# A change to a kernel

A Trainium2 kernel in Tile for eight cores. Each change is traced through the code before it is run; then its result is given, and at the end why.

## The inputs

From the reference program:

~~~python
kernel_name = 'mk_seq_preln_d2_jaxref_r8_dfd815'
~~~

The reference program's inputs, by name, type and shape, before any split over the cores:

~~~text
L0_attn_x: bfloat16 [1, 2048, 128]
L0_attn_Wq: bfloat16 [16, 128]
L0_attn_bq: bfloat16 [16]
L0_attn_Wk: bfloat16 [16, 128]
L0_attn_bk: bfloat16 [16]
L0_attn_Wv: bfloat16 [128, 128]
L0_attn_bv: bfloat16 [128]
L0_attn_gamma: bfloat16 [1]
L0_ffn_gate_w: bfloat16 [128, 64]
L0_ffn_gate_bias: bfloat16 [64]
L0_ffn_all_gate_proj: bfloat16 [64, 128, 96]
L0_ffn_all_up_proj: bfloat16 [64, 128, 96]
L0_ffn_all_down_proj: bfloat16 [64, 96, 128]
L0_ffn_sh_gate: bfloat16 [128, 192]
L0_ffn_sh_up: bfloat16 [128, 192]
L0_ffn_sh_down: bfloat16 [192, 128]
L1_attn_W_off: bfloat16 [128, 64]
L1_attn_b_off: bfloat16 [64]
L1_attn_W_attn: bfloat16 [128, 32]
L1_attn_b_attn: bfloat16 [32]
L1_attn_W_out: bfloat16 [128, 128]
L1_attn_b_out: bfloat16 [128]
L1_ffn_gate_w: bfloat16 [8, 128]
L1_ffn_gate_up_proj: bfloat16 [8, 1024, 128]
L1_ffn_down_proj: bfloat16 [8, 128, 512]
~~~

## The kernel

This version passes the check below.

~~~python
import concourse.bass as bass
from concourse import mybir
F32 = mybir.dt.float32
F32R = mybir.dt.float32r
BF16 = mybir.dt.bfloat16
FP16 = mybir.dt.float16
I32 = mybir.dt.int32
AF = mybir.ActivationFunctionType
ALU = mybir.AluOpType
AX = mybir.AxisListType
ET = mybir.EngineType
EPS = 1e-5
def input_shard_spec():
    return {}
def kernel(tc, ins, outs):
    nc = tc.nc
    out = outs[0]
    V, S, T, G = nc.vector, nc.scalar, nc.tensor, nc.gpsimd
    x = ins["L0_attn_x"]
    with (
        tc.sbuf_pool(name="const", bufs=1) as cp,
        tc.sbuf_pool(name="work", bufs=2) as wp,
        tc.sbuf_pool(name="small", bufs=2) as sp,
        tc.psum_pool(name="ps", bufs=1) as pp,
        tc.manual_schedule(engines={ET.PE, ET.Activation, ET.DVE, ET.Pool, ET.SP}),
    ):
        def big(shape=None):
            return pp.tile(shape or [128, 2, 512], F32, tag="big", bufs=3, name="big")
        def sm(shape, dt=F32):
            return pp.tile(shape, dt, tag="sm", bufs=2, name="sm")
        S.preload_act_table_set("natural_log_exp_and_others")
        pid = S.partition_id()
        xT = cp.tile([128, 1, 2048], BF16, name="xT")
        nc.sync.dma_start_transpose(xT[:], x[0, :, :])
        xo = cp.tile([128, 2, 128], BF16, name="xo")
        S.dma_start(out=xo[:], in_=x[0, bass.ds(pid * 256, 256), :].rearrange("(a p) d -> p a d", p=128))
        wqk = cp.tile([16, 2, 128], BF16, name="wqk")
        nc.sync.dma_start(out=wqk[:, 1, :], in_=ins["L0_attn_Wk"][:, :])
        nc.sync.dma_start(out=wqk[:, 0, :], in_=ins["L0_attn_Wq"][:, :])
        bqk = cp.tile([16, 2], BF16, name="bqk")
        nc.sync.dma_start(out=bqk[:, 1:2], in_=ins["L0_attn_bk"][:].unsqueeze(1))
        nc.sync.dma_start(out=bqk[:, 0:1], in_=ins["L0_attn_bq"][:].unsqueeze(1))
        wv = cp.tile([128, 128], BF16, name="wv")
        S.dma_start(out=wv[:], in_=ins["L0_attn_Wv"][:, :])
        oneb = cp.tile([128, 128], BF16, name="oneb")
        V.memset(oneb[:], 1.0)
        pw = sm([128, 128])
        for _ in range(33):
            T.matmul(pw[:], oneb[:], oneb[:], start=True, stop=True)
        ones32 = cp.tile([128, 128], F32, name="ones32")
        G.memset(ones32[:], 1.0)
        id32 = cp.tile([128, 128], F32, name="id32")
        G.affine_select(id32[:], ones32[:], [[-1, 128]], ALU.is_equal, 0.0, base=0, channel_multiplier=1)
        wT = cp.tile([128, 2, 4, 32], BF16, name="wT")
        G.memset(wT[:], 0.0)
        rep = cp.tile([16, 4, 32], BF16, name="rep")
        G.memset(rep[:], 0.0)
        kz = cp.tile([128, 4, 512], BF16, name="kz")
        G.memset(kz[:], 0.0)
        Va = cp.tile([128, 16, 8, 17], BF16, name="Va")
        G.memset(Va[:, :, :, 16:17], 1.0)
        bvb = cp.tile([128, 128], BF16, name="bvb")
        G.dma_start(out=bvb[:], in_=ins["L0_attn_bv"][:].partition_broadcast(128))
        gam = cp.tile([128, 1], BF16, name="gam")
        G.dma_start(out=gam[:], in_=ins["L0_attn_gamma"][:].partition_broadcast(128))
        gwb = cp.tile([128, 64], BF16, name="gwb")
        G.dma_start(out=gwb[:], in_=ins["L0_ffn_gate_w"][:, :])
        gbb = cp.tile([128, 64], BF16, name="gbb")
        G.dma_start(out=gbb[:], in_=ins["L0_ffn_gate_bias"][:].partition_broadcast(128))
        onec = cp.tile([128, 128], BF16, name="onec")
        V.memset(onec[:], 1.0 / 128)
        epst = cp.tile([128, 1], F32, name="epst")
        V.memset(epst[:], EPS)
        neg4 = cp.tile([1, 128], BF16, name="neg4")
        V.memset(neg4[:], -4.0)
        cmat = cp.tile([128, 128], BF16, name="cmat")
        V.tensor_scalar(cmat[:], id32[:], -1.0 / 128, None, ALU.add)
        idb = cp.tile([128, 128], BF16, name="idb")
        V.tensor_copy(idb[:], id32[:])
        V.tensor_copy(rep[:, :, 0:16], id32[0:16, 0:16].unsqueeze(1).broadcast_to([16, 4, 16]))
        idh = cp.tile([128, 128], FP16, name="idh")
        V.tensor_scalar(idh[:], id32[:], 4.0, None, ALU.mult)
        hmask = cp.tile([128, 8], F32, name="hmask")
        V.tensor_reduce(hmask[:], id32[:].rearrange("p (c a b) -> p a c b", c=4, b=2)[:, 0:8], AX.XY, ALU.add)
        sq = wp.tile([128, 2048], BF16, name="sq", tag="A", bufs=1)
        sqo = cp.tile([128, 256], BF16, name="sqo")
        xoT = cp.tile([128, 256], BF16, name="xoT")
        wqkc = cp.tile([16, 2, 128], BF16, name="wqkc")
        xcs = [sm([128, 512]), sm([128, 512]), big(), big()]
        bo = big()
        for c in range(4):
            xc = xcs[c][:] if c < 2 else xcs[c][:, 0, :]
            T.matmul(xc, cmat[:], xT[:, 0, c * 512:(c + 1) * 512], start=True, stop=True)
            S.activation(sq[:, c * 512:(c + 1) * 512], xc, AF.Square)
        pt = sm([128, 256], BF16)
        for hf in range(2):
            T.transpose(pt[:, hf * 128:(hf + 1) * 128], xo[:, hf, :], idb[:])
        V.tensor_copy(xoT[:], pt[:])
        T.matmul(bo[:, 0, 0:256], cmat[:], xoT[:], start=True, stop=True)
        S.activation(sqo[:], bo[:, 0, 0:256], AF.Square)
        kv = big()
        sc = 0.2 / 2 ** 0.5
        ws = sp.tile([16, 2], F32, name="ws")
        V.tensor_reduce(ws[:], wqk[:], AX.X, ALU.add)
        V.tensor_scalar(ws[:], ws[:], 1.0 / 128, None, ALU.mult)
        V.tensor_scalar(wqkc[:, 0, :], wqk[:, 0, :], ws[:, 0:1], sc, ALU.subtract, ALU.mult)
        V.tensor_scalar(wqkc[:, 1, :], wqk[:, 1, :], ws[:, 1:2], None, ALU.subtract)
        pt = sm([128, 2, 16], BF16)
        T.transpose(pt[:, 0, :], wqkc[:, 0, :], idb[0:16, 0:16])
        T.transpose(pt[:, 1, :], wqkc[:, 1, :], idb[0:16, 0:16])
        V.tensor_copy(wT[:, :, :, 0:16], pt[:].unsqueeze(2).broadcast_to([128, 2, 4, 16]))
        pb = sm([128, 2])
        T.matmul(pb[:], rep[:].rearrange("p a b -> p (a b)"), bqk[:], start=True, stop=True)
        bqk32 = cp.tile([128, 2], F32, name="bqk32")
        V.tensor_scalar(bqk32[:, 0:1], pb[:, 0:1], sc, None, ALU.mult)
        V.tensor_copy(bqk32[:, 1:2], pb[:, 1:2])
        for c in range(4):
            T.matmul(kv[32 * c:32 * c + 32, 0, :], onec[:, 0:32], sq[:, c * 512:(c + 1) * 512], start=True, stop=True, tile_position=(0, 32 * c))
        for c in range(4):
            T.matmul(kv[32 * c:32 * c + 32, 1, :], wT[:, 1, 0, :], xT[:, 0, c * 512:(c + 1) * 512], start=True, stop=True, tile_position=(0, 32 * c))
        lnk = wp.tile([128, 512], F32, name="lnk", tag="hid", bufs=4)
        S.activation(lnk[:], kv[:, 0, :], AF.Ln, bias=epst[:])
        S.activation(lnk[:], lnk[:], AF.Exp, scale=-0.5)
        bo2 = sm([128, 256])
        T.matmul(bo2[:], onec[:], sqo[:], start=True, stop=True)
        T.matmul(bo[:, 1, 0:256], wT[:, 0].rearrange("p a b -> p (a b)"), xoT[:], start=True, stop=True)
        lno = wp.tile([128, 256], F32, name="lno", tag="hid", bufs=4)
        S.activation(lno[:], bo2[:], AF.Ln, bias=epst[:])
        S.activation(lno[:], lno[:], AF.Exp, scale=-0.5)
        kf = wp.tile([128, 512], F32, name="kf", tag="hid", bufs=4)
        V.tensor_tensor(kf[:], kv[:, 1, :], lnk[:], ALU.mult)
        for c in range(4):
            rs = slice(32 * c, 32 * c + 16)
            if c in (1, 3):
                S.activation(kz[rs, c, :], kf[rs, :], AF.Identity, bias=bqk32[rs, 1:2])
            else:
                V.tensor_scalar(kz[rs, c, :], kf[rs, :], bqk32[rs, 1:2], None, ALU.add)
        qf = wp.tile([128, 256], F32, name="qf", tag="hid", bufs=4)
        V.tensor_tensor(qf[:], bo[:, 1, 0:256], lno[:], ALU.mult)
        qT = cp.tile([128, 256], BF16, name="qT")
        V.tensor_scalar(qT[:], qf[:], bqk32[:, 0:1], None, ALU.add)
        qz = cp.tile([128, 8, 256], BF16, name="qz")
        for h in range(8):
            V.tensor_scalar(qz[:, h, 0:128], qT[:, 0:128], hmask[:, h:h + 1], None, ALU.mult)
        Cq = cp.tile([128, 8, 256], BF16, name="Cq")
        PATH_A = {0, 1, 2}
        tiles = [(hf, nt) for hf in range(2) for nt in range(16)]
        st_ = {}
        def score(i):
            hf, nt = tiles[i]
            s = big()
            st_[i] = [s, None, None]
            c, j = divmod(nt, 4)
            for b in range(2):
                T.matmul(s[:, b, :], kz[:, c, j * 128:(j + 1) * 128], qz[:, 4 * b:4 * b + 4, hf * 128:(hf + 1) * 128], start=True, stop=True)
        def relu(i):
            hf, nt = tiles[i]
            s = st_[i][0]
            r = wp.tile([128, 2, 512], FP16, name="relu", tag="t2k", bufs=3)
            st_[i][1] = r
            if i in PATH_A:
                S.activation(r[:], s[:], AF.Relu)
            else:
                V.scalar_tensor_tensor(r[:].rearrange("p a (h m) -> p (a h) m", m=128), s[:].rearrange("p a (h m) -> p (a h) m", m=128), 0.0, Cq[:, :, hf * 128:(hf + 1) * 128], ALU.max, ALU.subtract)
        def pre():
            for i in range(3):
                score(i)
            for i in range(3):
                relu(i)
        kab = sp.tile([128, 1], F32, name="kab")
        V.tensor_reduce(kab[:], kf[:], AX.X, ALU.max, apply_absolute_value=True)
        qa = cp.tile([16, 256], BF16, name="qa")
        V.scalar_tensor_tensor(qa[:], qT[0:16], -1.0, qT[0:16], ALU.mult, ALU.max)
        bka = sp.tile([16, 1], F32, name="bka")
        V.scalar_tensor_tensor(bka[:], bqk32[0:16, 1:2], -1.0, bqk32[0:16, 1:2], ALU.mult, ALU.max)
        pre()
        pk = sm([1, 128])
        T.transpose(pk[:], kab[:], id32[:])
        kr = sp.tile([1, 32], F32, name="kr")
        V.tensor_reduce(kr[:], pk[:].rearrange("p (c r) -> p r c", c=4), AX.X, ALU.max)
        pk2 = sm([16, 1])
        T.matmul(pk2[:], kr[:, 0:16], ones32[0:1, 0:1], start=True, stop=True)
        kmx = sp.tile([16, 1], F32, name="kmx")
        V.tensor_scalar(kmx[:], pk2[:], bka[:], 1.25 * 1.02, ALU.add, ALU.mult)
        hk = cp.tile([16, 8, 128], BF16, name="hk")
        V.tensor_scalar(hk[:], hmask[0:16, :].unsqueeze(2).broadcast_to([16, 8, 128]), kmx[:], None, ALU.mult)
        def shift(hf):
            ms = slice(hf * 128, (hf + 1) * 128)
            for k in range(2):
                b = sm([128, 4, 128])
                for h in range(4):
                    T.matmul(b[:, h, :], hk[:, 4 * k + h, :], qa[:, ms], start=(h == 0), stop=(h == 3), skip_group_check=True)
                V.tensor_scalar(Cq[:, 4 * k:4 * k + 4, ms], b[:], -18.75, 13.0, ALU.add, ALU.max)
                yield
        def q_second():
            for h in range(8):
                V.tensor_scalar(qz[:, h, 128:256], qT[:, 128:256], hmask[:, h:h + 1], None, ALU.mult)
                if h % 2:
                    yield
        wvc = cp.tile([128, 128], BF16, name="wvc")
        wvT = cp.tile([128, 128], BF16, name="wvT")
        wvs = sp.tile([128, 1], F32, name="wvs")
        rc = cp.tile([128, 16], F32, name="rc")
        def values_prep():
            V.tensor_reduce(wvs[:], wv[:], AX.X, ALU.add)
            V.tensor_scalar(wvs[:], wvs[:], 1.0 / 128, None, ALU.mult)
            V.tensor_scalar(wvc[:], wv[:], wvs[:], None, ALU.subtract)
            pt = sm([128, 128], BF16)
            T.transpose(pt[:], wvc[:], idb[:])
            V.tensor_copy(wvT[:], pt[:])
            pv = sm([128, 16])
            for j in range(16):
                T.matmul(pv[:, j:j + 1], sq[:, j * 128:(j + 1) * 128], onec[:, 0:1], start=(j == 0), stop=(j == 15), skip_group_check=True)
            S.activation(rc[:], pv[:], AF.Ln, bias=epst[:])
            S.activation(rc[:], rc[:], AF.Exp, scale=-0.5)
        def values(c):
            vr = sm([128, 4, 8, 16])
            for j in range(4):
                n = c * 4 + j
                T.matmul(vr[:, j].rearrange("p a b -> p (a b)"), xT[:, 0, n * 128:(n + 1) * 128], wvT[:], start=(j == 0), stop=(j == 3), skip_group_check=True)
            V.tensor_tensor(Va[:, c * 4:(c + 1) * 4, :, 0:16], vr[:], rc[:, c * 4:(c + 1) * 4].unsqueeze(2).unsqueeze(3).broadcast_to([128, 4, 8, 16]), ALU.mult)
        Wg = cp.tile([128, 6144], BF16, name="Wg")
        Wu = cp.tile([128, 6144], BF16, name="Wu")
        Wd = cp.tile([128, 48, 128], BF16, name="Wd")
        shg = cp.tile([128, 192], BF16, name="shg")
        shu = cp.tile([128, 192], BF16, name="shu")
        shd = cp.tile([96, 2, 128], BF16, name="shd")
        def weight_loads():
            q = nc.sync
            q.dma_start(out=shg[:], in_=ins["L0_ffn_sh_gate"][:, :])
            q.dma_start(out=shu[:], in_=ins["L0_ffn_sh_up"][:, :])
            q.dma_start(out=shd[:], in_=ins["L0_ffn_sh_down"][:, :].rearrange("(a p) d -> p a d", a=2))
            q.dma_start(out=Wg[:].rearrange("p (e h) -> p e h", h=96), in_=ins["L0_ffn_all_gate_proj"][:, :, :].rearrange("e d h -> d e h"))
            q.dma_start(out=Wu[:].rearrange("p (e h) -> p e h", h=96), in_=ins["L0_ffn_all_up_proj"][:, :, :].rearrange("e d h -> d e h"))
            q.dma_start(out=Wd[:], in_=ins["L0_ffn_all_down_proj"][:, :, :].rearrange("e h d -> (e h) d").rearrange("(p c) d -> p c d", c=48))
        gup = cp.tile([128, 1, 8192], BF16, name="gup")
        dnT = cp.tile([128, 4, 1024], BF16, name="dnT")
        woff = cp.tile([128, 64], BF16, name="woff")
        wat = cp.tile([128, 32], BF16, name="wat")
        boff = cp.tile([1, 96], BF16, name="boff")
        wout = cp.tile([128, 128], BF16, name="wout")
        bout = cp.tile([1, 128], BF16, name="bout")
        gw1 = cp.tile([8, 128], BF16, name="gw1")
        wcat = cp.tile([128, 64], F32, name="wcat")
        bcat = cp.tile([1, 64], F32, name="bcat")
        bout32 = cp.tile([1, 128], F32R, name="bout32")
        one32r = cp.tile([1, 128], F32R, name="one32r")
        g1T = cp.tile([128, 8], F32, name="g1T")
        wsum = cp.tile([1, 128], F32, name="wsum")
        iota16 = cp.tile([128, 16, 32], BF16, name="iota16")
        iota8 = cp.tile([128, 8, 32], BF16, name="iota8")
        gam32 = cp.tile([128, 1], F32, name="gam32")
        gw32 = cp.tile([128, 64], F32, name="gw32")
        def late_loads():
            q = nc.sync
            q.dma_start(out=woff[:], in_=ins["L1_attn_W_off"][:, :])
            q.dma_start(out=wat[:], in_=ins["L1_attn_W_attn"][:, :])
            q.dma_start(out=boff[:, 0:64], in_=ins["L1_attn_b_off"][:].unsqueeze(0))
            q.dma_start(out=boff[:, 64:96], in_=ins["L1_attn_b_attn"][:].unsqueeze(0))
            q.dma_start(out=wout[:], in_=ins["L1_attn_W_out"][:, :])
            q.dma_start(out=bout[:], in_=ins["L1_attn_b_out"][:].unsqueeze(0))
            q.dma_start(out=gw1[:], in_=ins["L1_ffn_gate_w"][:, :])
            q.dma_start_transpose(gup[:], ins["L1_ffn_gate_up_proj"][:, :, :].rearrange("e i d -> (e i) d"))
            q.dma_start_transpose(dnT[:], ins["L1_ffn_down_proj"][:, :, :].rearrange("e d i -> (e d) i"))
            G.tensor_copy(wcat[:, 0:32], woff[:].rearrange("p (a b) -> p a b", b=2)[:, :, 0])
            G.tensor_copy(wcat[:, 32:64], wat[:])
            G.tensor_copy(bcat[:, 0:32], boff[:, 0:64].rearrange("p (a b) -> p a b", b=2)[:, :, 0])
            G.tensor_copy(bcat[:, 32:64], boff[:, 64:96])
            G.tensor_copy(bout32[:], bout[:])
            G.tensor_copy(one32r[:], ones32[0:1, :])
            G.iota(iota16[:], [[1, 16], [0, 32]], base=0, channel_multiplier=0, allow_small_or_imprecise_dtypes=True)
            G.iota(iota8[:], [[1, 8], [0, 32]], base=0, channel_multiplier=0, allow_small_or_imprecise_dtypes=True)
        def late_consts():
            p = sm([1, 128])
            T.matmul(p[:], oneb[:, 0:1], wout[:], start=True, stop=True)
            V.tensor_copy(wsum[:], p[:])
            yield
            p2 = sm([128, 8], BF16)
            T.transpose(p2[:], gw1[:], idb[0:8, 0:8])
            V.tensor_copy(g1T[:], p2[:])
            yield
        base = cp.tile([128, 2, 128], F32, name="base")
        def residual():
            G.tensor_copy(gam32[:], gam[:])
            G.tensor_copy(gw32[:], gwb[:])
            for hf in range(2):
                st = sp.tile([128, 6], F32, name="bst")
                V.bn_stats(st[:], xo[:, hf, :])
                mv = sp.tile([128, 2], F32, name="mv")
                V.bn_aggr(mv[:], st[:])
                r = sp.tile([128, 1], F32, name="r")
                S.activation(r[:], mv[:, 1:2], AF.Ln, bias=epst[:])
                S.activation(r[:], r[:], AF.Exp, scale=-0.5)
                yield
                t = sp.tile([128, 128], F32, name="xn")
                V.tensor_scalar(t[:], xo[:, hf, :], mv[:, 0:1], r[:], ALU.subtract, ALU.mult)
                V.tensor_tensor(t[:], t[:], xo[:, hf, :], ALU.add)
                V.scalar_tensor_tensor(base[:, hf, :], bvb[:], gam32[:], t[:], ALU.mult, ALU.add)
                yield
        def ln_stats(src):
            st = sp.tile([128, 6], F32, name="bst")
            V.bn_stats(st[:], src)
            mv = sp.tile([128, 2], F32, name="mv")
            V.bn_aggr(mv[:], st[:])
            return mv
        def newton(mv, out_):
            a = sp.tile([128, 1], F32, name="nwa")
            V.tensor_scalar(a[:], mv[:, 1:2], EPS, -0.5, ALU.add, ALU.mult)
            yield
            y = out_[:, 0:1]
            iy = y.bitcast(I32)
            V.tensor_scalar(iy, a[:].bitcast(I32), 1, None, ALU.logical_shift_right)
            yield
            V.tensor_scalar(iy, iy, -1, 0x5F3759DF + 0x3FC00000, ALU.mult, ALU.add)
            yield
            t = sp.tile([128, 1], F32, name="nwt")
            for _ in range(3):
                V.scalar_tensor_tensor(t[:], y, a[:], y, ALU.mult, ALU.mult)
                yield
                V.scalar_tensor_tensor(y, t[:], 1.5, y, ALU.add, ALU.mult)
                yield
            V.scalar_tensor_tensor(out_[:, 1:2], mv[:, 0:1], -1.0, y, ALU.mult, ALU.mult)
            yield
        def ln_silu(src, xn):
            st = sp.tile([128, 6], F32, name="bst")
            V.bn_stats(st[:], src)
            yield
            mv = sp.tile([128, 2], F32, name="mv")
            V.bn_aggr(mv[:], st[:])
            yield
            rm = sp.tile([128, 2], F32, name="rm")
            yield from newton(mv, rm)
            S.activation(xn, src, AF.Identity, scale=rm[:, 0:1], bias=rm[:, 1:2])
            yield
        x1 = cp.tile([128, 2, 128], F32, name="x1")
        xn1T = [cp.tile([128, 128], FP16, name=f"xn1T{hf}") for hf in range(2)]
        Mx = cp.tile([128, 2, 128], F32, name="Mx")
        Oacc = {}
        def post(hf, expset):
            O = Oacc[hf]
            rec = sp.tile([128, 8], F32, name="rec")
            V.reciprocal(rec[:], O[:, :, 16])
            yield
            V.tensor_scalar(rec[:], rec[:], gam32[:], None, ALU.mult)
            yield
            t = sp.tile([128, 8, 16], F32, name="ot")
            V.tensor_tensor(t[:], O[:, :, 0:16], rec[:].unsqueeze(2).broadcast_to([128, 8, 16]), ALU.mult)
            yield
            V.tensor_tensor(x1[:, hf, :], t[:].rearrange("p a b -> p (a b)"), base[:, hf, :], ALU.add)
            yield
            xn = sp.tile([128, 128], F32, name="xn")
            if expset:
                mv = ln_stats(x1[:, hf, :])
                yield
                r = sp.tile([128, 1], F32, name="r")
                S.activation(r[:], mv[:, 1:2], AF.Ln, bias=epst[:])
                S.activation(r[:], r[:], AF.Exp, scale=-0.5)
                yield
                V.tensor_scalar(xn[:], x1[:, hf, :], mv[:, 0:1], r[:], ALU.subtract, ALU.mult)
                yield
            else:
                yield from ln_silu(x1[:, hf, :], xn[:])
            pt = sm([128, 128])
            T.transpose(pt[:], xn[:], id32[:])
            yield
            t32 = sp.tile([128, 128], F32, name="t32")
            S.activation(t32[:], pt[:], AF.Copy)
            V.tensor_copy(xn1T[hf][:], pt[:])
            yield
            lg = sm([128, 64])
            T.matmul(lg[:], t32[:], gw32[:], start=True, stop=True)
            yield
            sc_ = sp.tile([128, 64], F32, name="sgs")
            if expset:
                S.activation(sc_[:], lg[:], AF.Exp, scale=-1.0)
                yield
                V.tensor_scalar(sc_[:], sc_[:], 1.0, None, ALU.add)
                yield
                V.reciprocal(sc_[:], sc_[:])
                yield
            else:
                S.activation(sc_[:], lg[:], AF.Tanh, scale=0.5)
                yield
                V.tensor_scalar(sc_[:], sc_[:], 0.5, 0.5, ALU.mult, ALU.add)
                yield
            bi = sp.tile([128, 64], F32, name="sgb")
            V.tensor_tensor(bi[:], sc_[:], gbb[:], ALU.add)
            yield
            m8 = sp.tile([128, 8], F32, name="m8")
            V.max(m8[:], bi[:])
            yield
            mk = sp.tile([128, 64], F32, name="mk")
            ssum = sp.tile([128, 1], F32, name="ssum")
            V.scalar_tensor_tensor(mk[:], bi[:], m8[:, 5:6], sc_[:], ALU.is_ge, ALU.mult, accum_out=ssum[:])
            yield
            V.tensor_scalar(ssum[:], ssum[:], 1e-20, None, ALU.add)
            yield
            V.reciprocal(ssum[:], ssum[:])
            yield
            mk2 = sp.tile([128, 64, 2], F32, name="mk2")
            V.tensor_scalar(mk2[:], mk[:].unsqueeze(2).broadcast_to([128, 64, 2]), ssum[:], 2.5, ALU.mult, ALU.mult)
            yield
            pm = sm([128, 128])
            T.transpose(pm[:], mk2[:].rearrange("p a b -> p (a b)"), id32[:])
            yield
            V.tensor_copy(Mx[:, hf, :], pm[:])
            yield
        def ident(i):
            hf, nt = tiles[i]
            s, r, _ = st_[i]
            for b in range(2):
                T.matmul(s[:, b, :], idh[:], r[:, b, :], start=False, stop=True, skip_group_check=True)
                if i in PATH_A:
                    T.matmul(s[:, b, :], neg4[:], Cq[0:1, 4 * b:4 * b + 4, hf * 128:(hf + 1) * 128], start=False, stop=True, skip_group_check=True)
        def expo(i):
            s = st_[i][0]
            P = wp.tile([128, 8, 128], BF16, name="P", tag="p2k", bufs=3)
            S.activation(P[:].rearrange("p a b -> p (a b)"), s[:].rearrange("p a b -> p (a b)"), AF.Exp)
            st_[i][2] = P
        def av(i):
            hf, nt = tiles[i]
            if nt == 0:
                Oacc[hf] = sm([128, 8, 17])
            P = st_[i][2]
            for h in range(8):
                T.matmul(Oacc[hf][:, h, :], P[:, h, :], Va[:, nt, h, :], start=(nt == 0 and h == 0), stop=(nt == 15), skip_group_check=True)
        late_loads()
        weight_loads()
        side = []
        def pump(n=1):
            for _ in range(n):
                while side:
                    try:
                        next(side[0])
                        break
                    except StopIteration:
                        side.pop(0)
        for _ in shift(0):
            pass
        values_prep()
        values(0)
        side += [residual(), late_consts(), q_second(), shift(1)]
        for i in range(33):
            if i < 32:
                ident(i)
                expo(i)
            if 3 <= i + 2 < 32:
                score(i + 2)
            if i >= 1:
                av(i - 1)
            if 3 <= i + 2 < 32:
                relu(i + 2)
            if i in (1, 4, 7):
                values({1: 1, 4: 2, 7: 3}[i])
            if i == 16:
                side.append(post(0, True))
            pump(2 if i > 1 else 0)
        pump(100)
        x2 = cp.tile([128, 2, 128], F32, name="x2")
        x3 = cp.tile([128, 2, 128], F32, name="x3")
        ob = cp.tile([128, 2, 128], BF16, name="ob")
        x0row = cp.tile([1, 128], F32, name="x0row")
        x0all = cp.tile([1, 8, 128], F32, name="x0all")
        R = cp.tile([128, 128], F32R, name="R")
        facc = {}
        l1out = {}
        def gu0(hf, g):
            b = big([128, 2, 4, 128])
            n, rows = (4, 128) if g else (2, 96)
            for j in range(n):
                for s, W, Wsh in ((0, Wg, shg), (1, Wu, shu)):
                    lhs = W[:].rearrange("p (r c) -> p c r", c=48)[:, (g - 1) * 4 + j, :] if g else Wsh[:, j * 96:(j + 1) * 96]
                    T.matmul(b[0:rows, s, j, :], lhs, xn1T[hf][:], start=(j == 0), stop=(j == n - 1), skip_group_check=True)
            return b
        POOL_G = {1, 3, 5, 6, 8, 10, 11}
        def mid0(hf, g, b):
            n, rows = (4, 128) if g else (2, 96)
            t = wp.tile([128, 4, 128], F32, name="silu", tag="t2k", bufs=3)
            S.activation(t[0:rows, 0:n], b[0:rows, 0, 0:n], AF.Silu)
            h = wp.tile([128, 4, 128], FP16, name="hid", tag="hid", bufs=4)
            if g == 0:
                V.tensor_tensor(h[0:rows, 0:n], b[0:rows, 1, 0:n], t[0:rows, 0:n], ALU.mult)
            else:
                v = wp.tile([128, 4, 128], F32, name="vv", tag="p2k", bufs=3)
                V.tensor_tensor(v[:], b[:, 1], t[:], ALU.mult)
                pump(rate[0])
                eng = G if g in POOL_G else V
                eng.tensor_tensor(h[:], v[:], Mx[:, hf, :].unsqueeze(1).broadcast_to([128, 4, 128]), ALU.mult)
            return h
        def dn0(hf, g, h):
            n, rows = (4, 128) if g else (2, 96)
            if g == 0:
                facc[hf] = sm([128, 128])
            for j in range(n):
                rhs = Wd[:, (g - 1) * 4 + j, :] if g else shd[:, j, :]
                T.matmul(facc[hf][:], h[0:rows, j, :], rhs, start=(g == 0 and j == 0), stop=(g == 12 and j == n - 1), skip_group_check=True)
            if g == 12:
                V.tensor_tensor(x2[:, hf, :], x1[:, hf, :], facc[hf][:], ALU.add)
        def gu1(hf, e):
            b = big([128, 2, 4, 128])
            tb = l1out[hf][0]
            for s in range(2):
                for j in range(4):
                    c0 = e * 1024 + s * 512 + j * 128
                    T.matmul(b[:, s, j, :], gup[:, 0, c0:c0 + 128], tb[:], start=(j == 0), stop=(j == 3), skip_group_check=True)
            return b
        def mid1(hf, e, b):
            t = wp.tile([128, 4, 128], F32, name="silu", tag="t2k", bufs=3)
            S.activation(t[:], b[:, 0], AF.Silu)
            h = wp.tile([128, 4, 128], FP16, name="hid1", tag="hid", bufs=4)
            V.tensor_tensor(h[:], b[:, 1], t[:], ALU.mult)
            return h
        def dn1(hf, e, h):
            if e % 4 == 0:
                facc[hf] = sm([128, 4, 128])
            a = facc[hf]
            for j in range(4):
                T.matmul(a[:, e % 4, :], h[:, j, :], dnT[:, j, e * 128:(e + 1) * 128], start=(e % 4 == 0 and j == 0), stop=(e % 4 == 3 and j == 3), skip_group_check=True)
            if e % 4 == 3:
                cb = l1out[hf][1]
                for k in range(4):
                    ee = e - 3 + k
                    res = x3[:, hf, :] if ee == 0 else facc[("r", hf)]
                    nres = ob[:, hf, :] if ee == 7 else sp.tile([128, 128], F32, name="res")[:]
                    V.scalar_tensor_tensor(nres, a[:, k, :], cb[:, ee:ee + 1], res, ALU.mult, ALU.add)
                    facc[("r", hf)] = nres
        rate = [1]
        def stream(groups, gu, mid, dn, lag, hook):
            n = len(groups)
            bs, hs = {}, {}
            for k in range(min(2, n)):
                bs[k] = gu(*groups[k])
            for k in range(n + lag):
                if k < n:
                    hs[k] = mid(*groups[k], bs.pop(k))
                    if k + 2 < n:
                        bs[k + 2] = gu(*groups[k + 2])
                if k >= lag:
                    dn(*groups[k - lag], hs.pop(k - lag))
                hook(k)
        ccx = {}
        def l1_chain(hf):
            xn = sp.tile([128, 128], F32, name="xn")
            yield from ln_silu(x2[:, hf, :], xn[:])
            if hf == 0:
                V.tensor_copy(x0row[:], xn[0:1, :])
                with tc.collective(replica_groups=[list(range(8))], shared_outs=[x0all[:]], sems=1) as cc:
                    (recv,) = cc.sems
                    cc.remote_dma_broadcast_einops(x0all[:], x0row[:], remote_sem=recv, repeat="R p f -> S p R f")
                    cc.wait_inc(recv, 16, acquire=[x0all[:]])
            pt = sm([128, 128])
            T.transpose(pt[:], xn[:], id32[:])
            yield
            t32 = sp.tile([128, 128], F32, name="t32")
            S.activation(t32[:], pt[:], AF.Copy)
            yield
            z = sm([128, 64])
            T.matmul(z[:], t32[:], wcat[:], start=True, stop=False)
            T.matmul(z[:], ones32[0:1, :], bcat[:], start=False, stop=True)
            yield
            off = sp.tile([128, 32], F32, name="off")
            V.tensor_scalar(off[:], z[:, 0:32], -128.0, 127.0, ALU.max, ALU.min)
            lgt = sp.tile([128, 32], F32, name="lgt")
            V.tensor_copy(lgt[:], z[:, 32:64])
            lg = lgt[:].rearrange("p (h q) -> p h q", q=4)
            a = sp.tile([128, 32], F32, name="ia")
            V.scalar_tensor_tensor(a[:], off[:], -1.0, off[:], ALU.mult, ALU.max)
            yield
            mx = sp.tile([128, 8], F32, name="mx")
            V.tensor_reduce(mx[:], lg, AX.X, ALU.max)
            ii = sp.tile([128, 32], I32, name="ii")
            V.tensor_copy(ii[:], a[:])
            yield
            d = sp.tile([128, 8, 4], F32, name="dd")
            V.tensor_tensor(d[:], lg, mx[:].unsqueeze(2).broadcast_to([128, 8, 4]), ALU.subtract)
            gt = sp.tile([128, 32], F32, name="gt")
            V.tensor_tensor(gt[:], ii[:], a[:], ALU.is_gt)
            yield
            th = sp.tile([128, 8, 4], F32, name="th")
            S.activation(th[:], d[:], AF.Tanh, scale=0.5)
            sg = sp.tile([128, 32], F32, name="sg")
            V.tensor_scalar(sg[:], off[:], 0.0, -2.0, ALU.is_lt, ALU.mult)
            fl = sp.tile([128, 32], F32, name="fl")
            V.tensor_tensor(fl[:], ii[:], gt[:], ALU.subtract)
            yield
            V.scalar_tensor_tensor(ii[:], sg[:], 1.0, fl[:], ALU.add, ALU.mult)
            de = sp.tile([128, 8, 4], F32, name="de")
            V.tensor_scalar(de[:], th[:], -1.0, 1.0, ALU.mult, ALU.add)
            yield
            ih = sp.tile([128, 32], I32, name="ih")
            V.tensor_scalar(ih[:], ii[:], 120, 3, ALU.bitwise_and, ALU.logical_shift_right)
            V.reciprocal(de[:], de[:])
            V.tensor_scalar(ii[:], ii[:], 7, None, ALU.bitwise_and)
            yield
            fh = sp.tile([128, 32], BF16, name="fh")
            V.tensor_copy(fh[:], ih[:])
            V.scalar_tensor_tensor(d[:], th[:], 1.0, de[:], ALU.add, ALU.mult)
            flb = sp.tile([128, 32], BF16, name="flb")
            V.tensor_copy(flb[:], ii[:])
            yield
            V.tensor_reduce(mx[:], d[:], AX.X, ALU.add)
            H = wp.tile([128, 16, 32], FP16, name="H16", bufs=1)
            V.tensor_tensor(H[:], iota16[:], fh[:].unsqueeze(1).broadcast_to([128, 16, 32]), ALU.is_equal)
            V.reciprocal(mx[:], mx[:])
            L = wp.tile([128, 8, 32], FP16, name="L8", bufs=1)
            V.tensor_tensor(L[:], iota8[:], flb[:].unsqueeze(1).broadcast_to([128, 8, 32]), ALU.is_equal)
            yield
            w = sp.tile([128, 32], FP16, name="wsm")
            V.tensor_tensor(w[:].rearrange("p (h q) -> p h q", q=4), d[:], mx[:].unsqueeze(2).broadcast_to([128, 8, 4]), ALU.mult)
            yield
            V.tensor_tensor(H[:], H[:], w[:].unsqueeze(1).broadcast_to([128, 16, 32]), ALU.mult)
            yield
            A = wp.tile([128, 128, 32], FP16, name="A", tag="A", bufs=1)
            A4 = A[:].rearrange("p (a b) j -> p a b j", b=8)
            pA = sm([128, 128])
            for q in range(4):
                V.tensor_tensor(A4[:, 4 * q:4 * q + 4], H[:, 4 * q:4 * q + 4].unsqueeze(2).broadcast_to([128, 4, 8, 32]), L[:].unsqueeze(1).broadcast_to([128, 4, 8, 32]), ALU.mult)
                yield
            for j in range(32):
                T.matmul(pA[:], A[:, :, j], idb[:], start=(j == 0), stop=(j == 31))
                if j % 16 == 15:
                    yield
            AT = sp.tile([128, 128], F32R, name="AT")
            V.tensor_copy(AT[:], pA[:])
            yield
            if hf == 0:
                p = sm([128, 128])
                T.matmul(p[:], x0all[0:1, 0, :], wsum[:], start=True, stop=True)
                yield
                V.tensor_copy(R[:], p[:])
                yield
            p = sm([128, 128])
            T.matmul(p[:], AT[:], R[:], start=True, stop=False)
            T.matmul(p[:], one32r[:], bout32[:], start=False, stop=True)
            yield
            V.tensor_tensor(x3[:, hf, :], x2[:, hf, :], p[:], ALU.add)
            yield
            xn = sp.tile([128, 128], F32, name="xn")
            yield from ln_silu(x3[:, hf, :], xn[:])
            pt = sm([128, 128])
            T.transpose(pt[:], xn[:], id32[:])
            yield
            t32 = sp.tile([128, 128], F32, name="t32")
            S.activation(t32[:], pt[:], AF.Copy)
            tb = sp.tile([128, 128], FP16, name="xn3T")
            V.tensor_copy(tb[:], pt[:])
            l1out[hf] = (tb, None)
            yield
            lg = sm([128, 8])
            T.matmul(lg[:], t32[:], g1T[:], start=True, stop=True)
            yield
            l = sp.tile([128, 8], F32, name="l8")
            V.tensor_copy(l[:], lg[:])
            yield
            m8 = sp.tile([128, 8], F32, name="m8")
            V.max(m8[:], l[:])
            yield
            b = sp.tile([128, 1], F32, name="b1")
            V.tensor_tensor(b[:], m8[:, 0:1], m8[:, 1:2], ALU.add)
            yield
            V.tensor_scalar(b[:], b[:], -0.5, None, ALU.mult)
            yield
            th = sp.tile([128, 8], F32, name="th8")
            S.activation(th[:], l[:], AF.Tanh, bias=b[:])
            yield
            V.tensor_scalar(th[:], th[:], 0.5, 0.5, ALU.mult, ALU.add)
            yield
            cb = sp.tile([128, 8], F32, name="cb")
            V.scalar_tensor_tensor(cb[:], l[:], m8[:, 1:2], th[:], ALU.is_ge, ALU.mult)
            l1out[hf] = (tb, cb)
            yield
        S.preload_act_table_set("silu_and_others")
        def hook(k):
            pump(rate[0])
        side.append(post(1, False))
        rate[0] = 2
        stream([(0, g) for g in range(13)], gu0, mid0, dn0, 3, hook)
        pump(200)
        side.append(l1_chain(0))
        rate[0] = 3
        stream([(1, g) for g in range(13)], gu0, mid0, dn0, 3, hook)
        pump(200)
        side.append(l1_chain(1))
        rate[0] = 6
        stream([(0, e) for e in range(8)], gu1, mid1, dn1, 2, hook)
        pump(200)
        rate[0] = 0
        stream([(1, e) for e in range(8)], gu1, mid1, dn1, 2, hook)
        oall = cp.tile([128, 8, 2, 128], BF16, name="oall")
        with tc.collective(replica_groups=[list(range(8))], shared_outs=[oall[:]], sems=1) as cc:
            (recv,) = cc.sems
            cc.remote_dma_broadcast_einops(oall[:], ob[:], remote_sem=recv, repeat="R p a f -> S p R a f")
            cc.wait_inc(recv, 16, acquire=[oall[:]])
        nc.sync.dma_start(out=out[0, :, :].rearrange("(r a p) d -> p r a d", r=8, p=128), in_=oall[:])
~~~

## The check

Each version is built for the chip and then run in the instruction-level simulator with its race detector on. The run must end, and the outputs must be finite and agree with the reference within bounds. A version can fail by a data race, a semaphore race, a deadlock, NaN or inf, wrong values, a read of memory that it has not written, or a refusal by the build. The simulator fills memory that was never written with NaN and refuses most reads of bytes that still belong to an earlier tile. Tile gives a tile its slot at its first write; tiles of one tag take their slots in the order in which the code first writes them, while other ready work may be reordered; a deadlock over slots is found when the kernel is built.

## Change 1, to the kernel above

~~~diff
--- before.py
+++ after.py
@@ -44,9 +44,11 @@
         S.dma_start(out=wv[:], in_=ins["L0_attn_Wv"][:, :])
         oneb = cp.tile([128, 128], BF16, name="oneb")
         V.memset(oneb[:], 1.0)
-        pw = sm([128, 128])
-        for _ in range(33):
-            T.matmul(pw[:], oneb[:], oneb[:], start=True, stop=True)
+        def warm(n):
+            pw = sm([128, 128])
+            for _ in range(n):
+                T.matmul(pw[:], oneb[:], oneb[:], start=True, stop=True)
+        warm(33)
         ones32 = cp.tile([128, 128], F32, name="ones32")
         G.memset(ones32[:], 1.0)
         id32 = cp.tile([128, 128], F32, name="id32")
@@ -55,6 +57,8 @@
         G.memset(wT[:], 0.0)
         rep = cp.tile([16, 4, 32], BF16, name="rep")
         G.memset(rep[:], 0.0)
+        neg4 = cp.tile([128, 128], BF16, name="neg4")
+        G.memset(neg4[:], 0.0)
         kz = cp.tile([128, 4, 512], BF16, name="kz")
         G.memset(kz[:], 0.0)
         Va = cp.tile([128, 16, 8, 17], BF16, name="Va")
@@ -67,12 +71,12 @@
         G.dma_start(out=gwb[:], in_=ins["L0_ffn_gate_w"][:, :])
         gbb = cp.tile([128, 64], BF16, name="gbb")
         G.dma_start(out=gbb[:], in_=ins["L0_ffn_gate_bias"][:].partition_broadcast(128))
+        gam32 = cp.tile([128, 1], F32, name="gam32")
+        gw32 = cp.tile([128, 64], F32, name="gw32")
         onec = cp.tile([128, 128], BF16, name="onec")
         V.memset(onec[:], 1.0 / 128)
         epst = cp.tile([128, 1], F32, name="epst")
         V.memset(epst[:], EPS)
-        neg4 = cp.tile([1, 128], BF16, name="neg4")
-        V.memset(neg4[:], -4.0)
         cmat = cp.tile([128, 128], BF16, name="cmat")
         V.tensor_scalar(cmat[:], id32[:], -1.0 / 128, None, ALU.add)
         idb = cp.tile([128, 128], BF16, name="idb")
@@ -82,66 +86,85 @@
         V.tensor_scalar(idh[:], id32[:], 4.0, None, ALU.mult)
         hmask = cp.tile([128, 8], F32, name="hmask")
         V.tensor_reduce(hmask[:], id32[:].rearrange("p (c a b) -> p a c b", c=4, b=2)[:, 0:8], AX.XY, ALU.add)
+        hmB = cp.tile([128, 8, 128], BF16, name="hmB")
+        V.tensor_copy(hmB[:], hmask[:].unsqueeze(2).broadcast_to([128, 8, 128]))
+        V.memset(neg4[0:1, :], -4.0)
+        sc = 0.2 / 2 ** 0.5
+        wqkc = cp.tile([16, 2, 128], BF16, name="wqkc")
+        ws = sp.tile([16, 2], F32, name="ws")
+        V.tensor_reduce(ws[:], wqk[:], AX.X, ALU.add)
+        V.tensor_scalar(ws[:], ws[:], 1.0 / 128, None, ALU.mult)
+        V.tensor_scalar(wqkc[:, 1, :], wqk[:, 1, :], ws[:, 1:2], None, ALU.subtract)
+        V.tensor_scalar(wqkc[:, 0, :], wqk[:, 0, :], ws[:, 0:1], sc, ALU.subtract, ALU.mult)
         sq = wp.tile([128, 2048], BF16, name="sq", tag="A", bufs=1)
         sqo = cp.tile([128, 256], BF16, name="sqo")
         xoT = cp.tile([128, 256], BF16, name="xoT")
-        wqkc = cp.tile([16, 2, 128], BF16, name="wqkc")
         xcs = [sm([128, 512]), sm([128, 512]), big(), big()]
-        bo = big()
         for c in range(4):
             xc = xcs[c][:] if c < 2 else xcs[c][:, 0, :]
             T.matmul(xc, cmat[:], xT[:, 0, c * 512:(c + 1) * 512], start=True, stop=True)
             S.activation(sq[:, c * 512:(c + 1) * 512], xc, AF.Square)
-        pt = sm([128, 256], BF16)
+        pt = pp.tile([128, 256], BF16, tag="sm", bufs=2, name="pto")
         for hf in range(2):
             T.transpose(pt[:, hf * 128:(hf + 1) * 128], xo[:, hf, :], idb[:])
         V.tensor_copy(xoT[:], pt[:])
-        T.matmul(bo[:, 0, 0:256], cmat[:], xoT[:], start=True, stop=True)
-        S.activation(sqo[:], bo[:, 0, 0:256], AF.Square)
-        kv = big()
-        sc = 0.2 / 2 ** 0.5
-        ws = sp.tile([16, 2], F32, name="ws")
-        V.tensor_reduce(ws[:], wqk[:], AX.X, ALU.add)
-        V.tensor_scalar(ws[:], ws[:], 1.0 / 128, None, ALU.mult)
-        V.tensor_scalar(wqkc[:, 0, :], wqk[:, 0, :], ws[:, 0:1], sc, ALU.subtract, ALU.mult)
-        V.tensor_scalar(wqkc[:, 1, :], wqk[:, 1, :], ws[:, 1:2], None, ALU.subtract)
+        bo = sm([128, 512])
+        T.matmul(bo[:, 0:256], cmat[:], xoT[:], start=True, stop=True)
+        S.activation(sqo[:], bo[:, 0:256], AF.Square)
+        kvv = big()
+        for c in range(4):
+            T.matmul(kvv[32 * c:32 * c + 32, 0, :], onec[:, 0:32], sq[:, c * 512:(c + 1) * 512], start=True, stop=True, tile_position=(0, 32 * c))
+        lnk = wp.tile([128, 512], F32, name="lnk", tag="hid", bufs=4)
+        S.activation(lnk[:], kvv[:, 0, :], AF.Ln, bias=epst[:])
+        S.activation(lnk[:], lnk[:], AF.Exp, scale=-0.5)
         pt = sm([128, 2, 16], BF16)
         T.transpose(pt[:, 0, :], wqkc[:, 0, :], idb[0:16, 0:16])
         T.transpose(pt[:, 1, :], wqkc[:, 1, :], idb[0:16, 0:16])
         V.tensor_copy(wT[:, :, :, 0:16], pt[:].unsqueeze(2).broadcast_to([128, 2, 4, 16]))
-        pb = sm([128, 2])
-        T.matmul(pb[:], rep[:].rearrange("p a b -> p (a b)"), bqk[:], start=True, stop=True)
+        kv = sm([128, 512])
+        for c in range(4):
+            T.matmul(kv[32 * c:32 * c + 32, :], wT[:, 1, 0, :], xT[:, 0, c * 512:(c + 1) * 512], start=True, stop=True, tile_position=(0, 32 * c))
+        bo2 = big()
+        T.matmul(bo2[:, 0, 0:256], onec[:], sqo[:], start=True, stop=True)
+        T.matmul(bo2[:, 0, 256:512], wT[:, 0].rearrange("p a b -> p (a b)"), xoT[:], start=True, stop=True)
+        lno = wp.tile([128, 256], F32, name="lno", tag="hid", bufs=4)
+        S.activation(lno[:], bo2[:, 0, 0:256], AF.Ln, bias=epst[:])
+        S.activation(lno[:], lno[:], AF.Exp, scale=-0.5)
+        pv = sm([128, 32])
+        T.matmul(pv[:, 24:26], rep[:].rearrange("p a b -> p (a b)"), bqk[:], start=True, stop=False, skip_group_check=True)
+        for j in range(16):
+            T.matmul(pv[:, j:j + 1], sq[:, j * 128:(j + 1) * 128], onec[:, 0:1], start=False, stop=False, skip_group_check=True)
+        for j in range(2):
+            T.matmul(pv[:, 16 + j:17 + j], sqo[:, j * 128:(j + 1) * 128], onec[:, 0:1], start=False, stop=False, skip_group_check=True)
+            T.matmul(pv[:, 18 + j:19 + j], xoT[:, j * 128:(j + 1) * 128], onec[:, 0:1], start=False, stop=(j == 1), skip_group_check=True)
+        rc = cp.tile([128, 18], F32, name="rc")
+        S.activation(rc[:], pv[:, 0:18], AF.Ln, bias=epst[:])
+        S.activation(rc[:], rc[:], AF.Exp, scale=-0.5)
         bqk32 = cp.tile([128, 2], F32, name="bqk32")
-        V.tensor_scalar(bqk32[:, 0:1], pb[:, 0:1], sc, None, ALU.mult)
-        V.tensor_copy(bqk32[:, 1:2], pb[:, 1:2])
-        for c in range(4):
-            T.matmul(kv[32 * c:32 * c + 32, 0, :], onec[:, 0:32], sq[:, c * 512:(c + 1) * 512], start=True, stop=True, tile_position=(0, 32 * c))
-        for c in range(4):
-            T.matmul(kv[32 * c:32 * c + 32, 1, :], wT[:, 1, 0, :], xT[:, 0, c * 512:(c + 1) * 512], start=True, stop=True, tile_position=(0, 32 * c))
-        lnk = wp.tile([128, 512], F32, name="lnk", tag="hid", bufs=4)
-        S.activation(lnk[:], kv[:, 0, :], AF.Ln, bias=epst[:])
-        S.activation(lnk[:], lnk[:], AF.Exp, scale=-0.5)
-        bo2 = sm([128, 256])
-        T.matmul(bo2[:], onec[:], sqo[:], start=True, stop=True)
-        T.matmul(bo[:, 1, 0:256], wT[:, 0].rearrange("p a b -> p (a b)"), xoT[:], start=True, stop=True)
-        lno = wp.tile([128, 256], F32, name="lno", tag="hid", bufs=4)
-        S.activation(lno[:], bo2[:], AF.Ln, bias=epst[:])
-        S.activation(lno[:], lno[:], AF.Exp, scale=-0.5)
+        V.tensor_scalar(bqk32[:, 0:1], pv[:, 24:25], sc, None, ALU.mult)
+        V.tensor_copy(bqk32[:, 1:2], pv[:, 25:26])
+        mo = cp.tile([128, 2], F32, name="mo")
+        V.tensor_copy(mo[:], pv[:, 18:20])
         kf = wp.tile([128, 512], F32, name="kf", tag="hid", bufs=4)
-        V.tensor_tensor(kf[:], kv[:, 1, :], lnk[:], ALU.mult)
-        for c in range(4):
+        V.tensor_tensor(kf[:], kv[:], lnk[:], ALU.mult)
+        def kzw(c, act):
             rs = slice(32 * c, 32 * c + 16)
-            if c in (1, 3):
+            if act:
                 S.activation(kz[rs, c, :], kf[rs, :], AF.Identity, bias=bqk32[rs, 1:2])
             else:
                 V.tensor_scalar(kz[rs, c, :], kf[rs, :], bqk32[rs, 1:2], None, ALU.add)
+        kzw(0, False)
+        kzw(1, True)
         qf = wp.tile([128, 256], F32, name="qf", tag="hid", bufs=4)
-        V.tensor_tensor(qf[:], bo[:, 1, 0:256], lno[:], ALU.mult)
+        V.tensor_tensor(qf[:], bo2[:, 0, 256:512], lno[:], ALU.mult)
         qT = cp.tile([128, 256], BF16, name="qT")
         V.tensor_scalar(qT[:], qf[:], bqk32[:, 0:1], None, ALU.add)
         qz = cp.tile([128, 8, 256], BF16, name="qz")
-        for h in range(8):
-            V.tensor_scalar(qz[:, h, 0:128], qT[:, 0:128], hmask[:, h:h + 1], None, ALU.mult)
+        def q_blocks(hf):
+            ms = slice(hf * 128, (hf + 1) * 128)
+            V.tensor_tensor(qz[:, :, ms], hmB[:], qT[:, ms].unsqueeze(1).broadcast_to([128, 8, 128]), ALU.mult)
+        warm(24)
+        q_blocks(0)
         Cq = cp.tile([128, 8, 256], BF16, name="Cq")
         PATH_A = {0, 1, 2}
         tiles = [(hf, nt) for hf in range(2) for nt in range(16)]
@@ -162,18 +185,19 @@
                 S.activation(r[:], s[:], AF.Relu)
             else:
                 V.scalar_tensor_tensor(r[:].rearrange("p a (h m) -> p (a h) m", m=128), s[:].rearrange("p a (h m) -> p (a h) m", m=128), 0.0, Cq[:, :, hf * 128:(hf + 1) * 128], ALU.max, ALU.subtract)
-        def pre():
-            for i in range(3):
-                score(i)
-            for i in range(3):
-                relu(i)
+        for i in range(3):
+            score(i)
+        warm(12)
+        for i in range(3):
+            relu(i)
         kab = sp.tile([128, 1], F32, name="kab")
         V.tensor_reduce(kab[:], kf[:], AX.X, ALU.max, apply_absolute_value=True)
+        kzw(2, False)
+        kzw(3, False)
         qa = cp.tile([16, 256], BF16, name="qa")
         V.scalar_tensor_tensor(qa[:], qT[0:16], -1.0, qT[0:16], ALU.mult, ALU.max)
         bka = sp.tile([16, 1], F32, name="bka")
         V.scalar_tensor_tensor(bka[:], bqk32[0:16, 1:2], -1.0, bqk32[0:16, 1:2], ALU.mult, ALU.max)
-        pre()
         pk = sm([1, 128])
         T.transpose(pk[:], kab[:], id32[:])
         kr = sp.tile([1, 32], F32, name="kr")
@@ -183,42 +207,37 @@
         kmx = sp.tile([16, 1], F32, name="kmx")
         V.tensor_scalar(kmx[:], pk2[:], bka[:], 1.25 * 1.02, ALU.add, ALU.mult)
         hk = cp.tile([16, 8, 128], BF16, name="hk")
-        V.tensor_scalar(hk[:], hmask[0:16, :].unsqueeze(2).broadcast_to([16, 8, 128]), kmx[:], None, ALU.mult)
+        V.tensor_scalar(hk[:], hmB[0:16], kmx[:], None, ALU.mult)
         def shift(hf):
             ms = slice(hf * 128, (hf + 1) * 128)
             for k in range(2):
                 b = sm([128, 4, 128])
                 for h in range(4):
                     T.matmul(b[:, h, :], hk[:, 4 * k + h, :], qa[:, ms], start=(h == 0), stop=(h == 3), skip_group_check=True)
+                yield
                 V.tensor_scalar(Cq[:, 4 * k:4 * k + 4, ms], b[:], -18.75, 13.0, ALU.add, ALU.max)
                 yield
         def q_second():
-            for h in range(8):
-                V.tensor_scalar(qz[:, h, 128:256], qT[:, 128:256], hmask[:, h:h + 1], None, ALU.mult)
-                if h % 2:
-                    yield
+            q_blocks(1)
+            yield
+        for _ in shift(0):
+            pass
         wvc = cp.tile([128, 128], BF16, name="wvc")
         wvT = cp.tile([128, 128], BF16, name="wvT")
         wvs = sp.tile([128, 1], F32, name="wvs")
-        rc = cp.tile([128, 16], F32, name="rc")
-        def values_prep():
-            V.tensor_reduce(wvs[:], wv[:], AX.X, ALU.add)
-            V.tensor_scalar(wvs[:], wvs[:], 1.0 / 128, None, ALU.mult)
-            V.tensor_scalar(wvc[:], wv[:], wvs[:], None, ALU.subtract)
-            pt = sm([128, 128], BF16)
-            T.transpose(pt[:], wvc[:], idb[:])
-            V.tensor_copy(wvT[:], pt[:])
-            pv = sm([128, 16])
-            for j in range(16):
-                T.matmul(pv[:, j:j + 1], sq[:, j * 128:(j + 1) * 128], onec[:, 0:1], start=(j == 0), stop=(j == 15), skip_group_check=True)
-            S.activation(rc[:], pv[:], AF.Ln, bias=epst[:])
-            S.activation(rc[:], rc[:], AF.Exp, scale=-0.5)
+        V.tensor_reduce(wvs[:], wv[:], AX.X, ALU.add)
+        V.tensor_scalar(wvs[:], wvs[:], 1.0 / 128, None, ALU.mult)
+        V.tensor_scalar(wvc[:], wv[:], wvs[:], None, ALU.subtract)
         def values(c):
             vr = sm([128, 4, 8, 16])
             for j in range(4):
                 n = c * 4 + j
                 T.matmul(vr[:, j].rearrange("p a b -> p (a b)"), xT[:, 0, n * 128:(n + 1) * 128], wvT[:], start=(j == 0), stop=(j == 3), skip_group_check=True)
             V.tensor_tensor(Va[:, c * 4:(c + 1) * 4, :, 0:16], vr[:], rc[:, c * 4:(c + 1) * 4].unsqueeze(2).unsqueeze(3).broadcast_to([128, 4, 8, 16]), ALU.mult)
+        def wv_prep():
+            pt = sm([128, 128], BF16)
+            T.transpose(pt[:], wvc[:], idb[:])
+            V.tensor_copy(wvT[:], pt[:])
         Wg = cp.tile([128, 6144], BF16, name="Wg")
         Wu = cp.tile([128, 6144], BF16, name="Wu")
         Wd = cp.tile([128, 48, 128], BF16, name="Wd")
@@ -249,8 +268,6 @@
         wsum = cp.tile([1, 128], F32, name="wsum")
         iota16 = cp.tile([128, 16, 32], BF16, name="iota16")
         iota8 = cp.tile([128, 8, 32], BF16, name="iota8")
-        gam32 = cp.tile([128, 1], F32, name="gam32")
-        gw32 = cp.tile([128, 64], F32, name="gw32")
         def late_loads():
             q = nc.sync
             q.dma_start(out=woff[:], in_=ins["L1_attn_W_off"][:, :])
@@ -284,17 +301,11 @@
             G.tensor_copy(gam32[:], gam[:])
             G.tensor_copy(gw32[:], gwb[:])
             for hf in range(2):
-                st = sp.tile([128, 6], F32, name="bst")
-                V.bn_stats(st[:], xo[:, hf, :])
-                mv = sp.tile([128, 2], F32, name="mv")
-                V.bn_aggr(mv[:], st[:])
-                r = sp.tile([128, 1], F32, name="r")
-                S.activation(r[:], mv[:, 1:2], AF.Ln, bias=epst[:])
-                S.activation(r[:], r[:], AF.Exp, scale=-0.5)
-                yield
                 t = sp.tile([128, 128], F32, name="xn")
-                V.tensor_scalar(t[:], xo[:, hf, :], mv[:, 0:1], r[:], ALU.subtract, ALU.mult)
-                V.tensor_tensor(t[:], t[:], xo[:, hf, :], ALU.add)
+                V.tensor_scalar(t[:], xo[:, hf, :], mo[:, hf:hf + 1], rc[:, 16 + hf:17 + hf], ALU.subtract, ALU.mult)
+                yield
+                G.tensor_tensor(t[:], t[:], xo[:, hf, :], ALU.add)
+                yield
                 V.scalar_tensor_tensor(base[:, hf, :], bvb[:], gam32[:], t[:], ALU.mult, ALU.add)
                 yield
         def ln_stats(src):
@@ -411,7 +422,7 @@
             for b in range(2):
                 T.matmul(s[:, b, :], idh[:], r[:, b, :], start=False, stop=True, skip_group_check=True)
                 if i in PATH_A:
-                    T.matmul(s[:, b, :], neg4[:], Cq[0:1, 4 * b:4 * b + 4, hf * 128:(hf + 1) * 128], start=False, stop=True, skip_group_check=True)
+                    T.matmul(s[:, b, :], neg4[:], Cq[:, 4 * b:4 * b + 4, hf * 128:(hf + 1) * 128], start=False, stop=True, skip_group_check=True)
         def expo(i):
             s = st_[i][0]
             P = wp.tile([128, 8, 128], BF16, name="P", tag="p2k", bufs=3)
@@ -435,27 +446,26 @@
                         break
                     except StopIteration:
                         side.pop(0)
-        for _ in shift(0):
-            pass
-        values_prep()
-        values(0)
-        side += [residual(), late_consts(), q_second(), shift(1)]
+        side += [q_second(), shift(1), residual()]
         for i in range(33):
             if i < 32:
                 ident(i)
                 expo(i)
+            if i == 0:
+                wv_prep()
+                values(0)
             if 3 <= i + 2 < 32:
                 score(i + 2)
+                relu(i + 2)
             if i >= 1:
                 av(i - 1)
-            if 3 <= i + 2 < 32:
-                relu(i + 2)
-            if i in (1, 4, 7):
-                values({1: 1, 4: 2, 7: 3}[i])
-            if i == 16:
-                side.append(post(0, True))
-            pump(2 if i > 1 else 0)
-        pump(100)
+            if i in (2, 4, 6):
+                values(i // 2)
+            elif i == 16:
+                side.extend([post(0, True), late_consts()])
+            elif i > 6:
+                pump(2)
+        pump(200)
         x2 = cp.tile([128, 2, 128], F32, name="x2")
         x3 = cp.tile([128, 2, 128], F32, name="x3")
         ob = cp.tile([128, 2, 128], BF16, name="ob")
~~~

### Trace

1. Inventory, in diff order.
   - `warm(n)` wraps the throwaway matmuls (tag `sm`).
   - `neg4` grows to [128,128], zeroed on Pool; row 0 becomes -4.
   - `gam32`/`gw32` are declared earlier.
   - `hmB` [128,8,128] is new; `ws`/`wqkc` move up.
   - The prologue is re-cut into `pto`, `bo` (sm), `kvv` (big), `kv` (sm), `bo2` (big) and `pv` [128,32] (sm); `rc` grows to 18 columns and `mo` is new.
   - `kzw` splits the `kz` writes; `q_blocks` replaces eight tensor_scalar calls.
   - `score`/`relu` 0..2 move before `kab`; `hk` reads `hmB`.
   - `shift` gains a yield; `values_prep` is split.
   - `residual` uses `mo`/`rc`, with an add on Pool.
   - `ident` contracts over 128 rows; loop order and pumps change.

2. `neg4`. `G.memset(neg4[:], 0.0)` precedes `V.memset(neg4[0:1, :], -4.0)`, overlapping bytes that Tile orders. The matmul now reads all 128 rows of `Cq`. Are all rows written? `shift` computes `b` from `hk[:, 4*k+h, :]`, which is [16,128], so the output has 128 rows, and `V.tensor_scalar(Cq[:, 4*k:4*k+4, ms], ...)` writes them all. The result is -4·Cq[0] plus finite zero products, so the value is unchanged.

3. `sm` slots (2) in first-write order: warm33, xcs0, xcs1, pto, bo, pt, kv, pv, warm24, warm12, pk, pk2, b, b. It is enough for each that the tile two before it, and all earlier ones, are released by accesses written earlier.
   - For pto the tile two before is xcs0, read by Square c=0.
   - For bo the tile two before is xcs1, read by Square c=1.
   - For pt the tile two before is pto, read by `V.tensor_copy(xoT[:], pt[:])`.
   - For kv the tile two before is bo, read into `sqo`.
   - For pv the tile two before is pt, read into `wT`.
   - For warm24 the tile two before is kv, read by `kf`, which is written above it.
   - For warm12 the tile two before is pv, read by `rc`, `bqk32` and `mo`, all above.
   - pk and pk2 follow the two warms, which have no reader. For the first `b` the tile two before is pk, read into `kr`; for the second it is pk2, read into `kmx`.

   No release lies behind its own waiter.

4. `big` slots (3): xcs2, xcs3, kvv, bo2, s0, s1, s2. bo2 takes xcs2 after its Square; s0 takes xcs3; s1 takes kvv after the `lnk` Ln; s2 takes bo2 after `lno` and `V.tensor_tensor(qf[:], bo2[:, 0, 256:512], ...)`. All these readers stand above `score(2)`. Banks: 3×2+2 = 8, as before.

5. `pv` accumulation. Do the flags destroy columns? Only `pv[:, 24:26]` has start=True. With M=128 it covers all four quadrants, so by the Trainium skill's PSUM page the bank's bits clear there. Columns 0..19 are then each written once with start=False, find a clear bit and overwrite. The reads are 0:18, 18:20 and 24:26, all written; columns 20..23 are never read. The K=16 first matmul shares the bank with K=128 ones, but both include the first row strip, so they are not separate concurrent row tiles.

6. `bo2` has two start=True matmuls in one bank. The second clears bits but not data, and neither half accumulates afterwards, so `lno` reads an intact 0:256. PE, ACT and DVE touching the bank are serialized by Tile's same-bank tracking.

7. Values in `rc`. `pv[:, 16+j]` is the mean over d of the centred squares of token block j, taken from `sqo`; `xoT` has the same token order, matching `xo[:, hf, :]`. `mo` is the mean with weight 1/128. The variance now comes through bf16 squares, where bn_stats was used before; rounding averages over 128 terms, and the same form already feeds K and Q. `ALU.subtract, ALU.mult` with `mo` and `rc` uses two F32 pointer scalars, so the same-dtype rule holds.

8. `kz` timing. `score(0..2)` have c=0, written by `kzw(0, False)`. c=1 is first read at `score(4)`, and `kzw(1, True)` is earlier. c=2,3 are written before the loop. `kf` shares tag `hid` with four slots: lnk, lno, kf, qf exactly fill them, so the late reads in `kzw(2)`, `kzw(3)` and `kab` lose nothing. Input, output and scalar start in one quadrant.

9. `hmB`, `qz`, `hk`. The mask is 0/1, exact in bf16, so `hmB*qT` equals the old product. `hk` uses `hmB[0:16]` and `kmx` of 16 rows; shapes agree. Roughly 2 KiB per partition is added, and the large tiles come to well under 208 KiB.

10. Main loop, first trips. i=0: ident(0), expo(0), `wv_prep`, `values(0)`. `Cq` half 0 exists, because `for _ in shift(0)` ran earlier. i=1: score(3), relu(3), then av(0) opens `Oacc[0]` and reads Va blocks 0..3, already written. `values(1)` at i=2 precedes av(4) at i=5; `values(2)` at i=4 precedes av(8) at i=9; `values(3)` at i=6 precedes av(12) at i=13. With `Oacc[0]` holding one slot, each `vr` is read before the next sm tile.

11. Do half-1 operands arrive by i=14, when `score(16)` and `relu(16)` run? Pumps begin at i=7, two per trip. i=7: `q_second`, then the first shift matmuls. i=8: that V write and the next matmuls. i=9: the second V write. `qz` and `Cq` half 1 are complete at i=9. Across shift's new yield no other sm tile is first written, since only side[0] is pumped and `values` has ended. `residual`'s six yields finish by i=12.

12. i=16 to 18. `post(0)` is appended with no pump. av(16) at i=17 opens `Oacc[1]`, so both sm slots are held. Post's reciprocal and scale run at i=17; its last read of `O` is at i=18. Its next sm tile, `pt`, is after that read, so one slot is free. `late_consts` comes behind it and takes one tile at a time.

13. Moving `relu` ahead of `av`: score(i+2) reuses the bank pair of tile i-1, whose `expo` was in the prior trip; t2k slot i-1 was last read by ident(i-1). No cycle. The final trip i=32 does av(31), then `pump(200)` drains everything before `gu0`.

14. Pool add `G.tensor_tensor(t[:], t[:], xo[:, hf, :], ALU.add)` is all SBUF, legal for Pool. `gam32`/`gw32` are still written in `residual` before `base` and `post`. Pool's earlier copies wait only on DMAs, so no cycle forms.

15. Weighing: no fault survived. The riskiest new access is the shared `pv` bank, closed by the single start=True on `pv[:, 24:26]` with disjoint columns after it; next is the double `Oacc` hold, closed by post reading `O` before its first `sm`. The forecast is a pass, with residual doubt on builder checks.

Verdict before the run: it passes the check (chance of passing: 86 in 100).

### Result

The version passed the check.

## Why change 1 passed

A near version deadlocked:

~~~text
concourse.bass_interp.DeadlockException: Deadlock detected!
Tile sm_621 (needed by I-622, InstMatmult from kernel.py::235) is waiting for a slot of tag 'sm' (without tag= or offset=, a tile's tag is its name) of pool 'ps' (bufs=2); all of that tag's slots are held by sm_456, sm_599.
If the tiles on a line above must be live at the same time, raise bufs= for their tag or give some of them another tag.
Core 0, ins I-623, InstMatmult from kernel.py::235 deadlocked waiting for instruction I-622, InstMatmult from kernel.py::235 to start in instruction I-623
[cut]
~~~

From that version to this one:

~~~diff
--- before.py
+++ after.py
@@ -447,5 +447,5 @@
                     except StopIteration:
                         side.pop(0)
-        side += [q_second(), shift(1), residual(), late_consts()]
+        side += [q_second(), shift(1), residual()]
         for i in range(33):
             if i < 32:
@@ -460,10 +460,10 @@
             if i >= 1:
                 av(i - 1)
-            if i in (2, 5, 9):
-                values({2: 1, 5: 2, 9: 3}[i])
+            if i in (2, 4, 6):
+                values(i // 2)
             elif i == 16:
-                side.append(post(0, True))
+                side.extend([post(0, True), late_consts()])
             elif i > 6:
-                pump(1 if i < 16 else 2)
+                pump(2)
         pump(200)
         x2 = cp.tile([128, 2, 128], F32, name="x2")
~~~

The place nearest to breaking is the tag `sm` with its two slots. From i=1 `Oacc[0]` holds one, until `post(0, True)` has read it at i=17 and 18. The change puts a `yield` into `shift` between the matmuls into `b` and `V.tensor_scalar(Cq[...], b[:], ...)`, so `b` can hold the other slot across trips. No new `sm` tile may then be first written before that read.

The passing loop keeps this: `values(i // 2)` at 2, 4 and 6 ends before `elif i > 6: pump(2)` starts. At i=7 `q_second` yields and `shift(1)` opens `b`; i=8 reads it and opens the second; i=9 reads that.

The near version called `values` at 2, 5 and 9 with one pump per trip up to i=15. At i=7 `q_second` yielded, at i=8 `shift(1)` opened `b`, and at i=9 `values(3)` wanted a slot for `vr`. Line 235 counts out to the matmul in `values`, so sm_621 is `vr`; counting tiles and instructions in one sequence back from it gives `b` at i=8 for sm_599 and `Oacc[0]` at i=1 for sm_456. The read of `b` was written only for i=10, on DVE behind `values(3)`'s own `V.tensor_tensor`, which needs `vr`.

The rule comes from the message and the slot rule given with the check. In the kernel before, `shift` had no such yield, so `b` was read in the same pump.

On a chip. No chip run of this version is shown, and a pass in the simulator leaves that open.

The trace in hindsight. The forecast was right. Step 11 decided it: it raised "shift's new yield" and closed it with "only side[0] is pumped and `values` has ended"; recounted, i=7, 8 and 9 are as it says. Step 10's trips for `values` and step 12's reads of `O` at 17 and 18 also hold. One detail of step 10 is wrong without effect: `av(0)` reads only block 0 of `Va`, and blocks 1 to 3 are read by `av(1)` to `av(3)`. Step 15 ranked the `pv` bank and the two `Oacc` tiles as riskiest, while the near run failed over `b` open beside `Oacc[0]`, which step 11 had already closed. The pass settles, for the simulator, the "residual doubt on builder checks" and the bf16 variance of step 7. No step rested on left-out lines.

To carry over. When, under `manual_schedule`, a yield is put between the write and the read of a PSUM tile in a pumped generator, list per trip which tiles of its tag are open, and check that, while they hold all of that tag's slots, no other code first writes that tag until the read is issued.
